# A change to a kernel

A Trainium2 kernel in raw Bass. Each change is traced through the code before it is run; then its result is given, and at the end why.

## The inputs

From the reference program:

~~~python
kernel_name = 'mk_macaron_d1_jaxref_r8_90a7e0'
_drawn_inputs = setup_inputs
def setup_inputs(seed: int=0):
    np.random.seed(seed)
    _w = jnp.asarray
    def _L0_attn_setup():
        import jax, jax.numpy as jnp
        import numpy as np
        N_HEAD = 16
        EPS = 1e-05
        ROPE_BASE = 10000.0
        key = jax.random.key(seed)
        ks = jax.random.split(key, 6)
        B, T, C = (2, 256, 128)
        s = 0.02
        return {'x': jax.random.normal(ks[0], (B, T, C), dtype=jnp.float32), 'wq': jax.random.normal(ks[1], (C, C), dtype=jnp.float32) * s, 'wk': jax.random.normal(ks[2], (C, C), dtype=jnp.float32) * s, 'wv': jax.random.normal(ks[3], (C, C), dtype=jnp.float32) * s, 'wproj': jax.random.normal(ks[4], (C, C), dtype=jnp.float32) * s, 'g_rms': jnp.ones((C // N_HEAD,), dtype=jnp.float32)}
    _L0_attn_in = _L0_attn_setup()
    def _L0_ffn_setup():
        import jax, jax.numpy as jnp
        import numpy as np
        D_MODEL, D_FF, N_EXP = (128, 512, 8)
        key = jax.random.key(seed)
        ks = jax.random.split(key, 8)
        s = lambda fan_in: 1.0 / np.sqrt(fan_in)
        x = jax.random.normal(ks[0], (4, 256, D_MODEL), dtype=jnp.float32)
        Wr = jax.random.uniform(ks[1], (N_EXP, D_MODEL), jnp.float32, -s(D_MODEL), s(D_MODEL))
        br = jax.random.uniform(ks[2], (N_EXP,), jnp.float32, -s(D_MODEL), s(D_MODEL))
        W1 = jax.random.uniform(ks[3], (N_EXP, D_FF, D_MODEL), jnp.float32, -s(D_MODEL), s(D_MODEL))
        b1 = jax.random.uniform(ks[4], (N_EXP, D_FF), jnp.float32, -s(D_MODEL), s(D_MODEL))
        W2 = jax.random.uniform(ks[5], (N_EXP, D_MODEL, D_FF), jnp.float32, -s(D_FF), s(D_FF))
        b2 = jax.random.uniform(ks[6], (N_EXP, D_MODEL), jnp.float32, -s(D_FF), s(D_FF))
        return {'x': x, 'Wr': Wr, 'br': br, 'W1': W1, 'b1': b1, 'W2': W2, 'b2': b2}
    _L0_ffn_in = _L0_ffn_setup()
    _d = {'L0_attn_x': _L0_attn_in['x'], 'L0_attn_wq': _L0_attn_in['wq'], 'L0_attn_wk': _L0_attn_in['wk'], 'L0_attn_wv': _L0_attn_in['wv'], 'L0_attn_wproj': _L0_attn_in['wproj'], 'L0_attn_g_rms': _L0_attn_in['g_rms'], 'L0_ffn_Wr': _L0_ffn_in['Wr'], 'L0_ffn_br': _L0_ffn_in['br'], 'L0_ffn_W1': _L0_ffn_in['W1'], 'L0_ffn_b1': _L0_ffn_in['b1'], 'L0_ffn_W2': _L0_ffn_in['W2'], 'L0_ffn_b2': _L0_ffn_in['b2']}
    _x0 = _d['L0_attn_x']
    _d['L0_attn_x'] = jax.random.normal(jax.random.fold_in(jax.random.key(seed), 1), (16, 256, 128), dtype=_x0.dtype)
    del _x0
    return _d
def setup_inputs(seed=0):
    import zlib
    import numpy as np
    out = dict(_drawn_inputs(seed))
    spreads = {'L0_attn_g_rms': (1.0, 0.6)}
    factors = {'L0_attn_wq': 6.196, 'L0_attn_wk': 8.0, 'L0_attn_wv': 5.443, 'L0_attn_wproj': 5.307}
    for name, (base, spread) in spreads.items():
        noise = np.random.default_rng([zlib.crc32(name.encode()), seed]).standard_normal(out[name].shape)
        drawn = base * np.exp(spread * noise) if base else spread * noise
        out[name] = jnp.asarray(drawn.astype(out[name].dtype))
    for name, factor in factors.items():
        out[name] = (out[name] * factor).astype(out[name].dtype)
    return out
~~~

## The kernel

This version passes the check below. Parts that the changes do not touch are left out, as marked.

~~~python
import concourse.bass as bass
from concourse import mybir
from contextlib import ExitStack
import numpy as np
P = 128
SEQ_TILES = 2
N_SEQ = 16
N_TILES = N_SEQ * SEQ_TILES
T = SEQ_TILES * P
N_HEAD = 16
HD = P // N_HEAD
N_EXP = 8
D_FF = 512
FC = D_FF // P
EPS = 1e-5
S_TILES = N_TILES + N_EXP - 1
N_PAIR = N_TILES // 2
CH = 4
N_CHUNK = N_TILES // CH
GH = 4
N_GRP = N_HEAD // GH
R_XS = 15
FIRST_XS = 7
R_WS = 3
R_YS = 6
LEAD = 5
SPLIT = 3 * HD
R_QK = 8
R_V = 5
MAX_LEAD = 6
QKT_LEAD = 7
FIRST = -20
GROUPS = (8, 16, N_TILES)
SINGLE, SECOND = GROUPS[0] + N_EXP - 1, GROUPS[1] + N_EXP - 1
TAIL_TILE = S_TILES - 6
RAMP_PE = {22: (-19, -18, -17), 23: (-16,), 24: (-15, -14), 25: (-13,), 26: (-12,), 27: (-11, -10), 29: (-9,), 31: (-8, -7)}
RAMP_ACT = dict(RAMP_PE)
RAMP_DVE = {21: (-20,), 24: (-19, -18, -17, -16), 25: (-15, -14, -13), 27: (-12, -11), 28: (-10,), 29: (-9,), 31: (-8,), 32: (-7,)}
RAMP_POOL = {23: (-20, -19, -18, -17, -16), 25: (-15, -14), 27: (-13, -12), 28: (-11, -10), 32: (-9, -8), 33: (-7,), 34: (-6, -5), 36: (-4,),
# ... lines 40 to 42 left out
RAMP_END = 0
NORM_TILE = {19: 1, 22: 2, 26: 3}
INVERSE_TILE = {20: 1, 23: 2, 27: 3}
HIGH_TILE = {28: 0, 33: 1}
LOW_TILE = 30
GATHERS = {5: 2, 10: 2, 15: 0, 16: 0, 17: 0}
COPY_TILE = {SINGLE + 2: 0, SECOND + 3: 1}
NMAX_TILE = S_TILES - 4
TABLES_TILE = 12
WP_TURN, WP_ROUTER = SINGLE + 1, SINGLE + 2
EARLY_LOADS = {15: (0, 1), 16: (2,), 17: (3,), 18: (4,), 19: (5,), 20: (6,), 21: (7,), 24: (8,), 26: (9,), 28: (10,), 30: (11,),
               32: (12,), 33: (13,), 34: (14,), 35: (15,)}
N_LOT = 1 + N_CHUNK
ROW = P + 3
ROW_STEP = P + 16
CAP = N_TILES * P + P
R_X2 = 15
ROUTE_LOTS = ((0, 12), (12, 20), (20, 26), (26, 32))
LAST_LOT = len(ROUTE_LOTS) - 1
POOL_NORM_AT = {32: 0, 45: 1}
POOL_LOGITS_AT = {35: 0, 48: 1}
NORM_AT = {56: 2}
INVERSE_AT = {34: 0, 47: 1, 57: 2}
LOGITS_AT = {57: 2}
HOT_AT = {37: 0, 49: 1, 57: 2}
PICK_AT = {38: 0, 50: 1, 57: 2}
SEEN_AT = {38: 0, 50: 1, 57: 2}
RANK_AT = {41: 0, 53: 1, 59: 2}
PLACE_AT = {42: 0, 54: 1, 59: 2}
STORE_AT = {43 + j: (j,) for j in range(12)} | {55: (12, 13), 56: (14, 15), 57: (16,), 58: (17, 18), 59: (19,),
                                                60: (20, 21), 61: (22, 23), 62: (24, 25)}
TABLE_AT = 60
FULL = ROUTE_LOTS[LAST_LOT - 1][1] - N_EXP + 1
TAIL = 65
FIRST_ROWS = 3
PAUSE = 352
LONG_PAUSE = 480
STORES_BEHIND = 8
LATE_LOADS = 3
DRAIN_FIRST = {1: (65,)}
DRAIN_SECOND = {2: (66, 67), 3: (68,)}
LAST = {"norm": 3, "inverse": 6, "logits": 4, "rank": 9}
XN_AT = {-20: 0, -16: 1, -10: 2, -8: 3, -2: 4}
GATHER_STEP = [0, 1, 2, 3, 4, 5, 6, 9, 10, 13, 14, 17, 18, 21, 22, 25]
def program(nc, x, wqkvT, wpT, g_rms, wrT, br, w1T, b1, w2T, b2,
            ident, before, ones, expert_rank, tile_start, rope_cos, rope_sin, out):
    F32, F32R, I32, BF16 = mybir.dt.float32, mybir.dt.float32r, mybir.dt.int32, mybir.dt.bfloat16
    ALU, ACT, AX = mybir.AluOpType, mybir.ActivationFunctionType, mybir.AxisListType.X
    ds = bass.ds
    rows = nc.dram_tensor("rows", [N_TILES * P, ROW_STEP], F32).ap()
    slots = nc.dram_tensor("slots", [N_EXP * CAP + P, ROW], F32).ap()
    mid = nc.dram_tensor("mid", [S_TILES * P, P], F32).ap()
    mid_first = nc.dram_tensor("mid_first", [SINGLE * P, P], F32).ap()
    mid_second = nc.dram_tensor("mid_second", [SECOND * P, P], F32).ap()
    x_tiles = x.rearrange("(j p) d -> p j d", p=P)
    row_tiles = rows.rearrange("(j p) d -> p j d", p=P)
    ctx = ExitStack()
    with ctx:
        def sb(name, shape, dt=F32):
            return ctx.enter_context(nc.sbuf_tensor(name, shape, dt))
        def pb(name, shape=(P, 512), dt=F32):
            return ctx.enter_context(nc.psum_tensor(name, list(shape), dt))
        def sem(name):
            return ctx.enter_context(nc.semaphore(name))
        XX = sb("XX", [P, N_TILES, ROW_STEP])
        X, Rstd, NegMr, Id = XX[:, :, 0:P], XX[:, :, P], XX[:, :, P + 1], XX[:, :, P + 2].bitcast(I32)
        XN = sb("XN", [P, 2 * SEQ_TILES, P])
        Sent = sb("Sent", [P, ROW])
        W2 = sb("W2", [P, N_EXP * D_FF])
        B2 = sb("B2", [P, N_EXP * P])
        B1rows = sb("B1rows", [N_EXP * FC, P])
        B1T = sb("B1T", [P, N_EXP * FC])
        Wqkv = sb("Wqkv", [P, 3 * P + N_EXP])
        WrC = Wqkv[:, 2 * P:2 * P + N_EXP]
        Wp = sb("Wp", [P, P + N_EXP])
        WpT = sb("WpT", [P, P])
        Unit = sb("Unit", [P, P])
        Wr = sb("Wr", [P, N_EXP])
        Wr32 = sb("Wr32", [P, 32])
        Br = sb("Br", [P, N_EXP])
        I = sb("I", [P, P])
        Before = sb("Before", [P, P])
# ... lines 125 to 192 left out
        XT = Pt[:].rearrange("p u h c t -> p (u h c t)").rearrange("p (c x) -> p c x", c=N_CHUNK)
# ... lines 194 to 198 left out
        Ys = sb("Ys", [P, R_YS, P])
        QkRaw = sb("QkRaw", [P, 2, SEQ_TILES, 2 * P + N_EXP])
        Vg = sb("Vg", [P, R_V, SEQ_TILES, N_GRP, GH * 32 + HD + 1])
        Sq = sb("Sq", [P, 2, 2, SEQ_TILES, P])
        LgT = Sq[:].rearrange("p u q t d -> p u (q t d)")
        Ss = sb("Ss", [P, 2, SEQ_TILES * 2 * N_HEAD])
        Rr = sb("Rr", [P, 2, SEQ_TILES * 2 * N_HEAD])
# ... lines 206 to 210 left out
        HL = sb("HL", [P, 2, 2, SEQ_TILES, N_HEAD, 4, HD], F32R)
# ... lines 212 to 221 left out
        PS = pb("PS", [P, 8, 512])
# ... lines 223 to 259 left out
        xnT_ready = sem("xnT_ready")
        logits_ps = sem("logits_ps")
        totals_ready = sem("totals_ready")
        after_ready = sem("after_ready")
        counts_ps = sem("counts_ps")
        slots_ready = sem("slots_ready")
        at_col = sem("at_col")
        at_tile = sem("at_tile")
        ids_ready = sem("ids_ready")
        tok_ps = sem("tok_ps")
        tok_ready = sem("tok_ready")
        rows_out = sem("rows_out")
        b1_ps = sem("b1_ps")
        b1_ready = sem("b1_ready")
        b2_ps = sem("b2_ps")
        b2_ready = sem("b2_ready")
        ring_moved = [sem(f"ring_moved{u}") for u in range(R_XS)]
        ws_ready = sem("ws_ready")
        xsT_ps = sem("xsT_ps")
        xsT_ready = sem("xsT_ready")
        bs_ready = sem("bs_ready")
        xb_ready = sem("xb_ready")
        h_ps = sem("h_ps")
        hA_ready = sem("hA_ready")
        hB_ready = sem("hB_ready")
        y_ps = sem("y_ps")
        y_ready = sem("y_ready")
        copied = sem("copied")
        y_kept = [sem(f"y_kept{u}") for u in range(R_YS)]
        mid_in = [None] + [sem(f"mid_in{i}") for i in range(1, N_LOT + 1)]
        lot_stats = sem("lot_stats")
        lot_terms = sem("lot_terms")
        xn_seq = sem("xn_seq")
        filled6 = sem("filled6")
        emptied6 = sem("emptied6")
        filled7 = sem("filled7")
        emptied7 = sem("emptied7")
        qkT_ps = sem("qkT_ps")
        qkT_ready = sem("qkT_ready")
        ss_ready = sem("ss_ready")
        ln_ready = sem("ln_ready")
        rr_ready = sem("rr_ready")
        rot_terms = sem("rot_terms")
        rot_ready = sem("rot_ready")
        rn_ready = sem("rn_ready")
        hi_ready = sem("hi_ready")
        hl_ready = sem("hl_ready")
        max_in = [sem(f"max_in{u}") for u in range(R_QK)]
        smax_ps = sem("smax_ps")
        smax_ready = sem("smax_ready")
        score_ps = sem("score_ps")
        exp_ready = sem("exp_ready")
        rden_ready = sem("rden_ready")
        const_done = sem("const_done")
        paused = sem("paused")
        block = ctx.enter_context(nc.Block())
        N_ALL = N_SEQ * N_GRP
        N_CONST = 20
        END = N_ALL + 5
        LOT = [None, slice(0, 2), slice(2, CH)] + [slice(CH * c, CH * c + CH) for c in range(1, N_CHUNK)]
        LN = [slice(0, N_TILES)] + LOT[1:] + [slice(a, b) for a, b in ROUTE_LOTS]
        STATS_AT = {(-3, 1)[c - 2] if c < 4 else 8 * c - 26: c + 2 for c in range(2, N_CHUNK)}
        ROOT_AT = {(-2, 2)[c - 2]: c + 2 for c in range(2, 4)}
        ROOT_BETWEEN = {8 * c - 22: c + 2 for c in range(4, N_CHUNK)}
        POOL_LOTS = 6
        GATHER_AT = {}
        for j in range(GROUPS[1], N_TILES):
            GATHER_AT.setdefault(GATHER_STEP[j - GROUPS[1]], []).append(j)
        def lot(j):
            return 1 if j < 2 else 2 + j // CH if j >= CH else 2
        B2_BANKS = 0, 1
        TURN_BANKS, LGT_BANKS, LG_BANKS = (0, 1, 4), (2, 3), (6, 5)
        COL_TILES = N_TILES // 4
        HIGH, LOW = ((0, slice(0, 3, 2)), (1, slice(0, 2))), ((0, 1), (1, 2))
        def group(m):
            return 0 <= m < N_ALL
        def seq(n, lead):
            b, r = divmod(n + lead, N_GRP)
            return b if r == 0 and 0 <= b < N_SEQ else -1
        def score_bank(m, pair):
            return 4 if pair else 0 if m % 2 else 2
        def in_pairs(m):
            return not group(m + MAX_LEAD)
        def max_bank(m, pair):
            return 2 if m < MAX_LEAD else 2 * ((m + pair) % 2)
        FILLED, EMPTIED = {6: filled6, 7: filled7}, {6: emptied6, 7: emptied7}
        where, used = {}, {6: 0, 7: 0}
        def use(bank, *key):
            used[bank] += 1
            where[key] = bank, used[bank]
        def late(n):
            return 0 <= n and group(n + QKT_LEAD)
        for n in range(FIRST, END):
# ... lines 353 to 360 left out
            if group(n + QKT_LEAD) and n < 0:
                use(7, "qkT", n + QKT_LEAD)
            for what, lead in (("qkv0", 16), ("qkv1", 14)):
                if seq(n, lead) >= 0:
                    use(7 if swap else 6, what, seq(n, lead))
# ... lines 366 to 368 left out
        def bank_of(*key):
            return where[key][0]
        def filled(*key):
            return FILLED[where[key][0]], where[key][1]
        def emptied(*key):
            return EMPTIED[where[key][0]], where[key][1]
        def free(*key):
            return EMPTIED[where[key][0]], where[key][1] - 1
        def qkT_bank(m):
            return 7 if m < QKT_LEAD else max_bank(m - 1, 0)
        def qkT_turned(m):
            return filled("qkT", m) if m < QKT_LEAD else (qkT_ps, m - QKT_LEAD + 1)
        def qkT_copied(m):
            return emptied("qkT", m) if m < QKT_LEAD else (qkT_ready, m - QKT_LEAD + 1)
        def norm_seq(n, ahead=0):
            b = [b for b in range(N_SEQ) if n == N_GRP * b - (11 if b < 3 else 10) - ahead]
            return b[0] if b else -1
        def rank_bank(i):
            return bank_of("rank", i)
        def xt_bank(n):
            return n % 2 if n < SINGLE else 0
        def y_bank(n):
            return 6 + n % 2 if n < SINGLE else 1
        def tile_expert(k, t):
            return (Exp2I if k and t >= FULL else ExpI)[0:1, t:t + 1]
        def h_bank(n):
            return 4 if tail(n) else 2 + 2 * (n % 2)
        def scattered(t):
            return 16 * (len(range(t % R_X2, S_TILES, R_XS)) + t // R_X2 + 1)
        def relus(n):
            return n - min(max(n - TAIL_TILE, 0), S_TILES - TAIL_TILE)
        def tail(n):
            return TAIL_TILE <= n < S_TILES
        def count(first, n, u):
            return len([t for t in range(first, n + 1) if t % R_YS == u])
        @block.sync
        def _(sp):
# ... lines 406 to 425 left out
            def maxima_rows(b):
                sp.wait_ge(*emptied("nmaxT", b))
                for g in range(N_GRP):
                    sp.dma_start(QkT[SPLIT:P:32, (N_GRP * b + g) % R_QK, 0, :].bitcast(F32),
                                 NmaxT[g:P:32, b % 2, :].bitcast(F32)).then_inc(max_in[(N_GRP * b + g) % R_QK], 16)
# ... lines 431 to 457 left out
            def ring_free(t):
                if t >= R_X2:
                    sp.wait_ge(ring_moved[t % R_X2], scattered(t - R_X2))
            def fetch_tile(t):
                ring_free(t)
                fetch_rows(t, first_row(t))
            def first_row(t):
                return sp.value_load(OffI[0:1, t:t + 1], min_val=0, max_val=N_EXP * CAP)
            def fetch_rows(t, first):
                sp.dma_start(Xs2[:, t % R_X2, :], slots[ds(first, P), :]).then_inc(x2_in[t % R_X2], 16)
# ... lines 468 to 491 left out
        def _(pool):
# ... lines 493 to 523 left out
            def pause(columns=PAUSE):
                if pauses[0]:
                    pool.wait_ge(paused, pauses[0])
                nc.gpsimd.memset(Unread[:, 0:columns], 0.0).then_inc(paused, 1)
                pauses[0] += 1
# ... lines 529 to 537 left out
            def stored(tiles):
                for u in range(R_YS):
                    pool.wait_ge(y_kept[u], 16 * count(0, tiles - 1, u))
# ... lines 541 to 557 left out
            def fetch(j):
                whole, tiles = (mid_first, SINGLE) if j < GROUPS[0] else (mid_second, SECOND) if j < GROUPS[1] else (mid, S_TILES)
                pool.indirect_dma_start(
                    X[:, j, :], None, whole,
                    bass.IndirectOffsetOnAxis(ap=SlotI[:, j:j + 1], axis=0),
                    bounds_check=tiles * P - 1, oob_is_err=False).then_inc(mid_in[lot(j)], 16)
                pause()
            pool_norms = list(range(POOL_LOTS, N_LOT + 1)) + [N_LOT + 1 + i for i in (*POOL_NORM_AT.values(), LAST_LOT)]
            pool_logits = [*POOL_LOGITS_AT.values(), LAST_LOT]
            def lot_layernorm(i):
                r = LN[i]
                pt, ps = nc.gpsimd.tensor_tensor, nc.gpsimd.tensor_scalar
                done = 3 * pool_norms.index(i)
                if i <= N_LOT:
                    pool.wait_ge(lot_stats, i)
                else:
                    pool.wait_ge(stats_done, N_CHUNK + r.stop // SEQ_TILES)
                pt(Dm[:, r], St[:, r, 1], St[:, r, 4], ALU.subtract)
                pt(Mean[:, r], St[:, r, 1], St[:, r, 4], ALU.add)
                pt(Var[:, r], St[:, r, 2], St[:, r, 5], ALU.add).then_inc(lot_terms, 1)
                pool.wait_ge(lot_terms, done + 1)
                pt(Dm[:, r], Dm[:, r], Dm[:, r], ALU.mult).then_inc(lot_terms, 1)
                ps(Mean[:, r], Mean[:, r], 0.5, None, ALU.mult)
                ps(Var[:, r], Var[:, r], 1.0 / P, EPS, ALU.mult, ALU.add)
                pool.wait_ge(lot_terms, done + 2)
                ps(Dm[:, r], Dm[:, r], 0.25, None, ALU.mult).then_inc(lot_terms, 1)
                pool.wait_ge(lot_terms, done + 3)
                pt(Var[:, r], Var[:, r], Dm[:, r], ALU.add).then_inc(ln_var, 1)
            def rope(b, tt):
                u = b % 2
                pool.wait_ge(*emptied(f"qkv{tt}", b))
                if b >= 2:
                    pool.wait_ge(rn_ready, b - 1)
                if b >= 1:
                    pool.wait_ge(rot_ready, SEQ_TILES * (b - 1) + tt + 1)
                heads = QkRaw[:, u, tt, 0:2 * P].rearrange("p (q h d) -> p q h d", q=2, d=HD)
                nc.gpsimd.tensor_tensor(Rot[:, u, :, tt, :].rearrange("p q (h d) -> p q h d", d=HD), heads,
                                        RopeA[:, tt].unsqueeze(2).to_broadcast([P, 2, N_HEAD, HD]), ALU.mult)
                half = HD // 2
                swapped = RotB[:, :, tt, :].rearrange("p q (h d) -> p q h d", d=HD)
                for a, c in ((0, half), (half, 0)):
                    last = nc.gpsimd.tensor_tensor(swapped[:, :, :, a:a + half], heads[:, :, :, c:c + half],
                                                   RopeB[:, tt, :, a:a + half].unsqueeze(2).to_broadcast([P, 2, N_HEAD, half]),
                                                   ALU.mult)
                last.then_inc(rot_terms, 1)
                if tt == 1:
                    j = SEQ_TILES * b
                    pool.wait_ge(std_ready, lot(j))
                    nc.gpsimd.tensor_tensor(Lg[:, j:j + SEQ_TILES, :], QkRaw[:, u, :, 2 * P:2 * P + N_EXP],
                                            Std[:, j:j + SEQ_TILES].unsqueeze(2).to_broadcast([P, SEQ_TILES, N_EXP]),
                                            ALU.mult).then_inc(logit_in, 1)
                pool.wait_ge(rot_terms, 2 * b + tt + 1)
                nc.gpsimd.tensor_tensor(Rot[:, u, :, tt, :], Rot[:, u, :, tt, :], RotB[:, :, tt, :], ALU.add).then_inc(rot_ready, 1)
            def split(b):
                u = b % 2
                pool.wait_ge(rn_ready, b + 1)
                pool.wait_ge(hl_ready, b)
                if b >= 2:
                    pool.wait_ge(*qkT_turned(N_GRP * (b - 2) + N_GRP - 1))
                n = SEQ_TILES * N_HEAD
                if b >= len(HIGH_TILE):
                    for qk, slots in HIGH:
                        hl = HL[:, u, qk].rearrange("p t h s d -> p (t h) s d")
                        last = nc.gpsimd.tensor_tensor(hl[:, :, slots, :],
                                                       Rn[:, u, n * qk:n * qk + n].unsqueeze(2).to_broadcast([P, n, 2, HD]),
                                                       Zero[:].unsqueeze(1).unsqueeze(1).to_broadcast([P, n, 2, HD]), ALU.add)
                    last.then_inc(hi_ready, 1)
                pool.wait_ge(hi_ready, b + 1)
                for qk, lo in LOW:
                    hl = HL[:, u, qk].rearrange("p t h s d -> p (t h) s d")
                    last = nc.gpsimd.tensor_tensor(hl[:, :, lo, :], Rn[:, u, n * qk:n * qk + n],
                                                   hl[:, :, 0, :].bitcast(F32), ALU.subtract)
                last.then_inc(hl_ready, 1)
            def lot_logits(i):
                r = slice(*ROUTE_LOTS[i])
                shape = [P, r.stop - r.start, N_EXP]
                pool.wait_ge(ln_rstd, N_LOT + 2 + i)
                nc.gpsimd.tensor_tensor(NegMr[:, r], Mean[:, r], Rstd[:, r], ALU.mult).then_inc(lg_terms, 1)
                pool.wait_ge(*emptied("proj", r.stop // SEQ_TILES - 1))
                nc.gpsimd.tensor_tensor(Lg[:, r], Lg[:, r], Rstd[:, r].unsqueeze(2).to_broadcast(shape), ALU.mult).then_inc(lg_terms, 1)
                pool.wait_ge(lg_terms, 2 * pool_logits.index(i) + 2)
                nc.gpsimd.tensor_scalar(NegMr[:, r], NegMr[:, r], -1.0, None, ALU.mult).then_inc(ln_shift, 1)
                nc.gpsimd.tensor_tensor(Lg[:, r], Lg[:, r], Br[:].unsqueeze(1).to_broadcast(shape), ALU.add).then_inc(lg_ready, 1)
            def step(n):
                if STATS_AT.get(n - 1, 0) >= POOL_LOTS:
# ... lines 643 to 694 left out
        def _(pe):
            def turn_chunk(c):
                pe.wait_ge(x_in[c], 16)
                if c >= len(TURN_BANKS):
                    pe.wait_ge(xnT_ready, c - len(TURN_BANKS) + 1)
                for u in range(CH):
                    last = nc.tensor.transpose(PS[:, TURN_BANKS[c % len(TURN_BANKS)], u * P:(u + 1) * P], X[:, CH * c + u, :], I[:])
                last.then_inc(xnT_ps, 1)
            def logits(r):
                pe.wait_ge(xnT_ready, CH * (r + 1))
                for i in range(CH):
                    last = nc.tensor.matmul(PS[32 * i:32 * i + 32, LGT_BANKS[r], :], Wr32[:], XT[:, CH * r + i, :],
                                            start=True, stop=True)
                last.then_inc(lgT_ps, 1)
            def turn_logits(r):
                pe.wait_ge(lgT_ready, r + 1)
                for u in range(CH):
                    last = nc.tensor.transpose(PS[:, LG_BANKS[r], u * P:(u + 1) * P], LgT[:, r, u * P:(u + 1) * P], I[:])
                last.then_inc(logits_ps, 1)
# ... lines 714 to 724 left out
            def rank(i):
# ... lines 726 to 731 left out
                last = nc.tensor.matmul(PS[:, bank, N_EXP:2 * N_EXP], Ones[:], Run[:, i, :], start=True, stop=True)
                last.then_inc(filled("rank", i)[0], 1)
            def invert():
                pe.wait_ge(ids_ready, 2)
# ... lines 736 to 810 left out
            def fill_const(count):
                for _ in range(count):
                    nc.tensor.matmul(PS[:, 7, :], Col[:, :, 0], Col[:].rearrange("p c i -> p (c i)").unsqueeze(1).to_broadcast([P, 2, 2 * P]),
                                     start=True, stop=True)
            def project_qkv(b, tt):
                if tt == 0:
                    pe.wait_ge(*emptied("turn", N_GRP * b - 17))
                pe.wait_ge(*free(f"qkv{tt}", b))
                nc.tensor.matmul(PS[:, bank_of(f"qkv{tt}", b), 0:3 * P + N_EXP], XnT[:, b % 2, tt * P:(tt + 1) * P], Wqkv[:],
                                 start=True, stop=True).then_inc(filled(f"qkv{tt}", b)[0], 1)
            def qk_transpose(m):
                b, g = divmod(m, N_GRP)
# ... lines 823 to 828 left out
                else:
                    pe.wait_ge(*free("qkT", m))
                for qk in range(2):
                    for tt in range(SEQ_TILES):
                        v = HL[:, u, qk, tt, heads].bitcast(F32).rearrange("p h s d -> p (h s d)")
                        last = nc.tensor.transpose(PS[:, qkT_bank(m), qk * T + tt * P:qk * T + (tt + 1) * P], v, I[:])
                last.then_inc(qkT_turned(m)[0], 1)
            def max_scores(m, pair):
# ... lines 837 to 854 left out
            def max_transpose(b):
                pe.wait_ge(smax_ready, 2 * N_GRP * (b + 1))
                for tt in range(SEQ_TILES):
                    last = nc.tensor.transpose(PS[:, bank_of("nmaxT", b), tt * P:(tt + 1) * P], Smax[:, b % 2, tt, :], I[:])
                last.then_inc(filled("nmaxT", b)[0], 1)
            def scores(m):
                b, g = divmod(m, N_GRP)
# ... lines 862 to 896 left out
            def y_transpose(b):
                pe.wait_ge(*emptied("yu", 2 * b + 1))
                for tt in range(SEQ_TILES):
                    for p in range(2):
                        at = (2 * tt + p) * P
                        last = nc.tensor.transpose(PS[:, bank_of("yb", b), at:at + P], YuT[:, (2 * b + p) % N_GRP, tt * P:(tt + 1) * P], I[:])
                last.then_inc(filled("yb", b)[0], 1)
            def turn(n):
                b, c = seq(n, -7), seq(n, 17)
                if c == 0:
                    pe.wait_ge(wpr_ready, 1)
                if b >= 0:
                    pe.wait_ge(*emptied("yb", b))
                    for tt in range(SEQ_TILES):
                        last = nc.tensor.transpose(PS[:, 7, tt * P:(tt + 1) * P], Yn[:, tt, :], I[:])
# ... lines 912 to 916 left out
            def project(b):
                pe.wait_ge(*emptied("turn", N_GRP * b + 7))
                for tt in range(SEQ_TILES):
                    last = nc.tensor.matmul(PS[:, bank_of("proj", b), tt * (P + N_EXP):(tt + 1) * (P + N_EXP)], YnT[:, tt * P:(tt + 1) * P], Wp[:],
                                            start=True, stop=True)
                last.then_inc(filled("proj", b)[0], 1)
            def wp_turn():
                pe.wait_ge(wp_in, 16 * N_HEAD)
                pe.wait_ge(y_ready, SINGLE)
                nc.tensor.transpose(PS[:, 7, 0:P], Wp[:, 0:P], I[:]).then_inc(wpT_ps, 1)
            def wp_router():
                pe.wait_ge(rope_in, 16 * 5)
                pe.wait_ge(wr_centred, 2)
                pe.wait_ge(wpT_ready, 1)
                nc.tensor.matmul(PS[:, 7, P:P + N_EXP], WpT[:], WrC, start=True, stop=True).then_inc(wpr_ps, 1)
# ... lines 932 to 1002 left out
        def _(act):
            def copy(dst, src):
                return nc.scalar.activation(dst, src, ACT.Copy)
# ... lines 1006 to 1013 left out
            def chunk_copy(c):
                act.wait_ge(xnT_ps, c + 1)
                copy(XT[:, c, :], PS[:, TURN_BANKS[c % len(TURN_BANKS)], :]).then_inc(xnT_ready, 1)
            def logits_copy(r):
                act.wait_ge(lgT_ps, r + 1)
                copy(LgT[:, r, :], PS[:, LGT_BANKS[r], :]).then_inc(lgT_ready, 1)
            def ids():
                act.wait_ge(at_tile, 1)
                act.wait_ge(const_done, N_CONST)
                nc.scalar.activation(Ids[:, :, 1, :, :], AtTile[:], ACT.Copy, scale=Row[:, 0:1]).then_inc(ids_ready, 1)
            def experts(k):
                K0 = k * S_TILES
                def x_evacuate(t):
                    n = K0 + t
                    act.wait_ge(xsT_ps, n + 1)
                    if n >= 2:
                        act.wait_ge(h_ps, n - 1)
                    copy(XsT[:, n % 2, :], PS[:, xt_bank(n), 0:P]).then_inc(xsT_ready, 1)
# ... lines 1032 to 1041 left out
                def w_copy(t):
                    n = K0 + t
                    e = act.value_load(tile_expert(k, t), min_val=0, max_val=N_EXP - 1)
                    if n >= R_WS:
                        act.wait_ge(h_ps, n - R_WS + 1)
                    copy(Ws[:, n % R_WS, :], W1[:, ds(e * D_FF, D_FF)]).then_inc(ws_ready, 1)
                def begin():
                    act.wait_ge(slots_ready, k + 1)
                    act.wait_ge(w1_in, 16 * 2)
                    for t in range(R_WS):
                        w_copy(t)
# ... lines 1053 to 1080 left out
                                step(n)
                            if t in HIGH_TILE:
                                high(HIGH_TILE[t])
                return begin, run
            def exps(m, pair):
                act.wait_ge(score_ps, 2 * m + pair + 1)
                if pair == 0 and m == 0:
                    act.wait_ge(y_ready, S_TILES)
                nc.scalar.activation(Pt[:, m % 2, 2 * pair:2 * pair + 2, :, :].rearrange("p h c t -> p (h c t)"),
                                     PS[:, score_bank(m, pair):score_bank(m, pair) + 2, :].rearrange("p h t -> p (h t)"),
                                     ACT.Exp, bias=1.0).then_inc(exp_ready, 1)
            def yu_copy(j):
                b = j // 2
                act.wait_ge(*filled("yu", j))
                if b >= 2:
                    act.wait_ge(*filled("yb", b - 2))
                copy(YuT[:, j % N_GRP, :], PS[:, 6, 0:T]).then_inc(emptied6, 1)
            def max_copy(b):
                act.wait_ge(*filled("nmaxT", b))
                if b >= 2:
                    act.wait_ge(score_ps, 2 * N_GRP * (b - 1))
                nc.scalar.activation(NmaxT[:, b % 2, :], PS[:, bank_of("nmaxT", b), 0:T], ACT.Copy, bias=-1.0, scale=-1.0).then_inc(emptied("nmaxT", b)[0], 1)
            def turn_copy(n):
                b, c = seq(n, -7), seq(n, 17)
                act.wait_ge(*filled("turn", n))
                if b >= 0:
                    last = copy(YnT[:], PS[:, 7, 0:T])
                if c >= 0:
                    if c >= 2:
                        act.wait_ge(*filled("qkv1", c - 2))
                    last = copy(XnT[:, c % 2, 0:T], PS[:, 7, T:2 * T])
                last.then_inc(emptied7, 1)
            def qkv_square(b, tt):
                act.wait_ge(*filled(f"qkv{tt}", b))
                if b >= 2:
                    act.wait_ge(ss_ready, b - 1)
                qk = PS[:, bank_of(f"qkv{tt}", b), 0:2 * P].rearrange("p (q d) -> p q d", q=2)
                nc.scalar.activation(Sq[:, b % 2, :, tt, :], qk, ACT.Square)
            def qkv_copy(b, tt):
                if b >= 2:
                    act.wait_ge(rot_ready, 2 * (b - 2) + 2)
                if b >= R_V:
                    act.wait_ge(*filled("yu", 2 * (b - R_V) + 1))
                copy(QkRaw[:, b % 2, tt, :], PS[:, bank_of(f"qkv{tt}", b), 0:2 * P + N_EXP])
                copy(Vg[:, b % R_V, tt, :, 0:GH * 32].rearrange("p k (h r) -> p k h r", r=32)[:, :, :, 0:HD],
                     PS[:, bank_of(f"qkv{tt}", b), 2 * P + N_EXP:3 * P + N_EXP].rearrange("p (k h d) -> p k h d", k=N_GRP, d=HD)).then_inc(emptied(f"qkv{tt}", b)[0], 1)
            def qkT_copy(m):
                act.wait_ge(*qkT_turned(m))
                if m >= R_QK:
                    act.wait_ge(score_ps, 2 * (m - R_QK + 1))
                copy(QkT[:, m % R_QK].rearrange("p q t -> p (q t)"), PS[:, qkT_bank(m), :]).then_inc(qkT_copied(m)[0], 1)
            def inverse_root(b):
                u = b % 2
                act.wait_ge(ss_ready, b + 1)
                if b >= 2:
                    act.wait_ge(rn_ready, b - 1)
                nc.scalar.activation(Rr[:, u], Ss[:, u], ACT.Ln, scale=1.0 / HD, bias=Eps[:, 0:1]).then_inc(ln_ready, 1)
                act.wait_ge(ln_ready, b + 1)
                nc.scalar.activation(Rr[:, u], Rr[:, u], ACT.Exp, scale=-0.5).then_inc(rr_ready, 1)
            def first_copy(n):
                if seq(n, 16) >= 0:
                    qkv_square(seq(n, 16), 0)
                    qkv_copy(seq(n, 16), 0)
            def second_square(n):
                if seq(n, 14) >= 0:
                    qkv_square(seq(n, 14), 1)
            def second_copy(n):
                if seq(n, 14) >= 0:
                    qkv_copy(seq(n, 14), 1)
            def small_copy(n):
                if seq(n, 2) >= 0:
                    max_copy(seq(n, 2))
                if ("turn", n) in where:
                    turn_copy(n)
            def high(b):
                u, n = b % 2, SEQ_TILES * N_HEAD
                act.wait_ge(rn_ready, b + 1)
                for qk, slots in HIGH:
                    hl = HL[:, u, qk].rearrange("p t h s d -> p (t h) s d")
                    last = copy(hl[:, :, slots, :], Rn[:, u, n * qk:n * qk + n].unsqueeze(2).to_broadcast([P, n, 2, HD]))
                last.then_inc(hi_ready, 1)
            def step(n):
                if group(n):
                    exps(n, 0)
                if late(n - 1):
                    second_copy(n - 1)
                if not late(n):
                    small_copy(n)
                if n in ROOT_BETWEEN:
                    inverse_deviation(ROOT_BETWEEN[n])
                if group(n):
                    exps(n, 1)
                if group(n - 1) and n % 2 == 0:
                    yu_copy(n // 2 - 1)
                if group(n + QKT_LEAD):
                    qkT_copy(n + QKT_LEAD)
                if late(n):
                    first_copy(n)
                    second_square(n)
                    small_copy(n)
                if n in ROOT_AT:
                    inverse_deviation(ROOT_AT[n])
                if norm_seq(n, 1) >= 0:
                    inverse_root(norm_seq(n, 1))
# ... lines 1185 to 1217 left out
        def _(dve):
            def link(ins):
                links[0] += 1
                ins.then_inc(step_done, 1)
                dve.wait_ge(step_done, links[0])
            links = [0]
            tt_, ts_ = nc.vector.tensor_tensor, nc.vector.tensor_scalar
            def stats(r, done):
                for j in range(r.start, r.stop):
                    last = nc.vector.bn_stats(St[:, j, :], X[:, j, :])
                last.then_inc(done, 1)
# ... lines 1229 to 1237 left out
            def variance(i):
                r = LN[i]
                ts_(Mean[:, r], Mean[:, r], 0.5, None, ALU.mult)
                link(tt_(Dm[:, r], Dm[:, r], Dm[:, r], ALU.mult))
                link(nc.vector.scalar_tensor_tensor(out=Var[:, r], in0=Dm[:, r], scalar=P / 4.0, in1=Var[:, r],
                                                    op0=ALU.mult, op1=ALU.add))
                ts_(Var[:, r], Var[:, r], 1.0 / P, EPS, ALU.mult, ALU.add).then_inc(ln_var, 1)
            def layernorm(i):
                moments(i)
                variance(i)
            def row_shift(i):
                r = slice(*ROUTE_LOTS[i - 1]) if i else slice(0, N_TILES)
                dve.wait_ge(ln_rstd, N_LOT + 1 + i if i else 1)
                nc.vector.scalar_tensor_tensor(out=NegMr[:, r], in0=Mean[:, r], scalar=-1.0, in1=Rstd[:, r],
                                               op0=ALU.mult, op1=ALU.mult).then_inc(ln_shift, 1)
            def scaled_logits(r, logits):
                shape = [P, r.stop - r.start, N_EXP]
                link(tt_(Lg[:, r], logits, Rstd[:, r].unsqueeze(2).to_broadcast(shape), ALU.mult))
                link(tt_(Lg[:, r], Lg[:, r], Br[:].unsqueeze(1).to_broadcast(shape), ALU.add))
            def one_hot(r):
                shape = [P, r.stop - r.start, N_EXP]
                over_experts = lambda a: a.unsqueeze(2).to_broadcast(shape)
                ranks = Rank[:].unsqueeze(1).to_broadcast(shape)
                link(nc.vector.tensor_reduce(Mx[:, r], Lg[:, r], AX, ALU.max))
                link(tt_(Hot[:, r], Lg[:, r], over_experts(Mx[:, r]), ALU.is_ge))
                link(tt_(Lg[:, r], Hot[:, r], ranks, ALU.mult))
            def pick(r):
                shape = [P, r.stop - r.start, N_EXP]
                over_experts = lambda a: a.unsqueeze(2).to_broadcast(shape)
                ranks = Rank[:].unsqueeze(1).to_broadcast(shape)
                link(nc.vector.tensor_reduce(Mx[:, r], Lg[:, r], AX, ALU.max))
                link(tt_(Hot[:, r], ranks, over_experts(Mx[:, r]), ALU.is_equal))
            def seen(r):
                for e in range(N_EXP):
                    last = nc.vector.tensor_tensor_scan(Seen[:, r, e], OneCol[:, r], Hot[:, r, e], 0.0, ALU.mult, ALU.add)
                return last
# ... lines 1274 to 1292 left out
            def whole_tiles(counts, up):
                shift = P.bit_length() - 1
                link(ts_(PadI[:], counts, float(P - 1 if up else 0), None, ALU.add))
                link(ts_(PadI[:], PadI[:], shift, shift, ALU.logical_shift_right, ALU.logical_shift_left))
                link(nc.vector.tensor_copy(Pad[:], PadI[:]))
            def ends():
                link(nc.vector.tensor_tensor_scan(End[:], OneCol[:, 0:N_EXP], Pad[:], 0.0, ALU.mult, ALU.add))
            def tile_experts(a, b, into):
                shape = [P, b - a, N_EXP]
                link(tt_(ExpC[:, a:b], End[:].unsqueeze(1).to_broadcast(shape),
                         Start[:, 0:b - a].unsqueeze(2).to_broadcast(shape), ALU.is_le))
                link(nc.vector.tensor_reduce(ExpF[:, a:b], ExpC[:, a:b], AX, ALU.add))
                return ts_(into[:, a:b], ExpF[:, a:b], float(N_EXP - 1), None, ALU.min)
            def tile_offsets(a, b):
                shape = [P, b - a, N_EXP]
                link(tt_(ExpC[:, a:b], ExpC[:, a:b], Gap[:].unsqueeze(1).to_broadcast(shape), ALU.mult))
                link(nc.vector.tensor_reduce(OffF[:, a:b], ExpC[:, a:b], AX, ALU.add))
                link(tt_(OffF[:, a:b], OffF[:, a:b], Start[:, 0:b - a], ALU.add))
            def lot_logits(i):
                r = slice(*ROUTE_LOTS[i])
                row_shift(i + 1)
                dve.wait_ge(*emptied("proj", r.stop // SEQ_TILES - 1))
                scaled_logits(r, Lg[:, r])
            def lot_seen(i):
# ... lines 1317 to 1323 left out
            def lot_take(i):
                rank = PS[:, rank_bank(i), 0:2 * N_EXP]
                dve.wait_ge(*filled("rank", i))
                if i == len(ROUTE_LOTS) - 1:
                    tt_(SentI[:], rank[:, N_EXP:2 * N_EXP], Region[:], ALU.add).then_inc(sent_ready, 1)
                if i:
                    link(nc.vector.tensor_copy(Counts[:], rank[:, N_EXP:2 * N_EXP]))
                nc.vector.scalar_tensor_tensor(out=Base[:], in0=rank[:, 0:N_EXP], scalar=-1.0, in1=Region[:],
                                               op0=ALU.add, op1=ALU.add).then_inc(emptied("rank", i)[0], 1)
            def lot_place(i):
                dve.wait_ge(*emptied("rank", i))
                slot_numbers(slice(*ROUTE_LOTS[i])).then_inc(lot_ready, 1)
            def full_table():
# ... lines 1337 to 1385 left out
                def pairs(v):
                    return v.rearrange("p (b i) -> p b i", i=2).unsqueeze(2)
# ... lines 1388 to 1476 left out
                        if t == WP_ROUTER:
                            dve.wait_ge(wpr_ps, 1)
                            nc.vector.tensor_copy(Wp[:, P:P + N_EXP], PS[:, 7, P:P + N_EXP]).then_inc(wpr_ready, 1)
                        if t in NORM_TILE:
                            reload(NORM_TILE[t])
                            layernorm(NORM_TILE[t])
                        for n in RAMP_DVE.get(t, ()):
                            step(n)
                        if t == LOW_TILE:
                            low(0)
            def reload(i):
                dve.wait_ge(mid_in[i], 16 * (LOT[i].stop - LOT[i].start))
                stats(LOT[i], lot_stats)
            def rope_tables():
                half = HD // 2
                dve.wait_ge(rope_in, 16 * 5)
                for qk in range(2):
                    scale = HD ** -0.5 if qk == 0 else 1.0
                    for a, c in ((0, half), (half, 0)):
                        wide = [P, SEQ_TILES, half]
                        g_same = G8[:, a:a + half].unsqueeze(1).to_broadcast(wide)
                        g_swap = G8[:, c:c + half].unsqueeze(1).to_broadcast(wide)
                        nc.vector.scalar_tensor_tensor(out=RopeA[:, :, qk, a:a + half], in0=Cos[:, :, a:a + half],
                                                       scalar=scale, in1=g_same, op0=ALU.mult, op1=ALU.mult)
                        last = nc.vector.scalar_tensor_tensor(out=RopeB[:, :, qk, a:a + half], in0=Sin[:, :, a:a + half],
                                                              scalar=scale, in1=g_swap, op0=ALU.mult, op1=ALU.mult)
                last.then_inc(tables_ready, 1)
                dve.wait_ge(tables_ready, 1)
            def xn(b):
                dve.wait_ge(ln_rstd, lot(SEQ_TILES * b) + 1)
                if b >= 2:
                    dve.wait_ge(*filled("turn", N_GRP * (b - 2) - 17))
                for j in range(SEQ_TILES * b, SEQ_TILES * (b + 1)):
                    last = nc.vector.scalar_tensor_tensor(out=XN[:, j % (2 * SEQ_TILES), :], in0=X[:, j, :], scalar=Mean[:, j:j + 1],
                                                          in1=Rstd[:, j:j + 1].to_broadcast([P, P]),
                                                          op0=ALU.subtract, op1=ALU.mult)
                last.then_inc(xn_seq, 1)
            def sums(b):
                u = b % 2
                dve.wait_ge(*emptied("qkv1", b))
                if b >= 2:
                    dve.wait_ge(rr_ready, b - 1)
                nc.vector.tensor_reduce(Ss[:, u], Sq[:, u].rearrange("p q t (h d) -> p (q t h) d", d=HD),
                                        AX, ALU.add).then_inc(ss_ready, 1)
            def normalise(b):
                u = b % 2
                dve.wait_ge(rr_ready, b + 1)
                dve.wait_ge(rot_ready, SEQ_TILES * (b + 1))
                if b >= 2:
                    dve.wait_ge(hl_ready, b - 1)
                n = SEQ_TILES * 2 * N_HEAD
                tt_(Rn[:, u], Rot[:, u].rearrange("p q t (h d) -> p (q t h) d", d=HD),
                    Rr[:, u].unsqueeze(2).to_broadcast([P, n, HD]), ALU.mult).then_inc(rn_ready, 1)
            def low(b):
                u, n = b % 2, SEQ_TILES * N_HEAD
                dve.wait_ge(hi_ready, b + 1)
                for qk, lo in LOW:
                    hl = HL[:, u, qk].rearrange("p t h s d -> p (t h) s d")
                    last = tt_(hl[:, :, lo, :], Rn[:, u, n * qk:n * qk + n], hl[:, :, 0, :].bitcast(F32), ALU.subtract)
                last.then_inc(hl_ready, 1)
            def maxima(m, pair):
                b, g = divmod(m, N_GRP)
                dve.wait_ge(smax_ps, 2 * m + pair + 1)
                if b >= 2:
                    dve.wait_ge(*filled("nmaxT", b - 2))
                at = 64 * pair + g
                nc.vector.tensor_reduce(Smax[:, b % 2, :, at:at + 33:32].rearrange("p t h -> p h t"),
                                        PS[:, max_bank(m, pair):max_bank(m, pair) + 2, :].rearrange("p h (t s) -> p h t s", s=T),
                                        AX, ALU.max).then_inc(smax_ready, 1)
            def y_normalise(b):
                dve.wait_ge(*filled("yb", b))
                yb = PS[:, 7, :].rearrange("p (n r) -> p n r", r=32)[:, :, 0:2 * (HD + 1)].rearrange("p n (j r) -> p n j r", j=2)
                nc.vector.reciprocal(Rden[:], yb[:, :, :, HD]).then_inc(rden_ready, 1)
                dve.wait_ge(rden_ready, b + 1)
                if b >= 1:
                    dve.wait_ge(*filled("turn", N_GRP * (b - 1) + 7))
                tt_(Yn[:].rearrange("p t (n j d) -> p (t n) j d", j=2, d=HD), yb[:, :, :, 0:HD],
                    Rden[:].unsqueeze(3).to_broadcast([P, SEQ_TILES * N_HEAD // 2, 2, HD]), ALU.mult)\
                    .then_inc(emptied7, 1)
            def residual(b):
                dve.wait_ge(*filled("proj", b))
                xs = X[:, SEQ_TILES * b:SEQ_TILES * (b + 1), :]
                ps = PS[:, bank_of("proj", b), 0:SEQ_TILES * (P + N_EXP)].rearrange("p (t d) -> p t d", d=P + N_EXP)
                lg = Lg[:, SEQ_TILES * b:SEQ_TILES * (b + 1), :]
                dve.wait_ge(logit_in, b + 1)
                tt_(xs, ps[:, :, 0:P], xs, ALU.add)
                tt_(lg, ps[:, :, P:P + N_EXP], lg, ALU.add).then_inc(emptied("proj", b)[0], 1)
            def residual_stats(b):
                dve.wait_ge(*emptied("proj", b))
                stats(slice(SEQ_TILES * b, SEQ_TILES * b + SEQ_TILES), stats_done)
            def small_take(n):
                if seq(n, -5) >= 0:
                    y_normalise(seq(n, -5))
                if seq(n, -8) >= 0:
                    residual(seq(n, -8))
                    if not late(n + 1):
                        residual_stats(seq(n, -8))
            def step(n):
                if n in RANK_AT:
                    lot_take(RANK_AT[n])
                if group(n + MAX_LEAD) and n >= 0:
                    maxima(n + MAX_LEAD, 0)
                if not late(n):
                    small_take(n)
                if late(n) and seq(n - 1, -8) >= 0:
                    residual_stats(seq(n - 1, -8))
                if group(n + MAX_LEAD):
                    maxima(n + MAX_LEAD, 1)
                if n < 0:
                    if n in XN_AT:
                        xn(XN_AT[n])
                elif seq(n, 20) >= 0:
                    xn(seq(n, 20))
                if late(n):
                    small_take(n)
                if n in STATS_AT:
                    reload(STATS_AT[n])
                    if STATS_AT[n] < POOL_LOTS:
                        layernorm(STATS_AT[n])
                if seq(n, 13) >= 0:
                    sums(seq(n, 13))
                if n in PLACE_AT:
                    lot_place(PLACE_AT[n])
                if n in NORM_AT:
                    layernorm(N_LOT + 1 + NORM_AT[n])
                if n in LOGITS_AT:
                    lot_logits(LOGITS_AT[n])
                if n in HOT_AT:
                    if HOT_AT[n] < len(POOL_LOGITS_AT):
                        dve.wait_ge(lg_ready, HOT_AT[n] + 1)
                    one_hot(slice(*ROUTE_LOTS[HOT_AT[n]]))
                if n in PICK_AT:
                    pick(slice(*ROUTE_LOTS[PICK_AT[n]]))
                if n in SEEN_AT:
                    lot_seen(SEEN_AT[n])
                if norm_seq(n) >= 0:
                    normalise(norm_seq(n))
                if n == TABLE_AT:
                    full_table()
            def last_lot(t, place):
                i = LAST_LOT
                r = slice(*ROUTE_LOTS[i])
                tiles = slice(FULL, S_TILES)
                shape, wide = [P, r.stop - r.start, N_EXP], [P, S_TILES - FULL, N_EXP]
                ranks = Rank[:].unsqueeze(1).to_broadcast(shape)
                largest = Mx[:, r].unsqueeze(2).to_broadcast(shape)
                rank = PS[:, rank_bank(i), 0:2 * N_EXP]
                shift = P.bit_length() - 1
                def settled():
                    dve.wait_ge(step_done, links[0])
                def mark(ins):
                    links[0] += 1
                    ins.then_inc(step_done, 1)
                if (t, place) == (7, 0):
                    dve.wait_ge(lg_ready, len(POOL_LOGITS_AT) + 1)
                    mark(nc.vector.tensor_reduce(Mx[:, r], Lg[:, r], AX, ALU.max))
                if (t, place) == (7, 1):
                    settled()
                    mark(tt_(Hot[:, r], Lg[:, r], largest, ALU.is_ge))
                if (t, place) == (7, 2):
                    settled()
# ... lines 1638 to 1655 left out
                if (t, place) == (9, 0):
                    dve.wait_ge(*filled("rank", i))
                    tt_(SentI[:], rank[:, N_EXP:2 * N_EXP], Region[:], ALU.add).then_inc(sent_ready, 1)
                    mark(nc.vector.tensor_copy(Counts[:], rank[:, N_EXP:2 * N_EXP]))
                    nc.vector.scalar_tensor_tensor(out=Base[:], in0=rank[:, 0:N_EXP], scalar=-1.0, in1=Region[:],
                                                   op0=ALU.add, op1=ALU.add).then_inc(emptied("rank", i)[0], 1)
                if (t, place) == (9, 1):
                    dve.wait_ge(*emptied("rank", i))
                    mark(tt_(Place[:, r], Seen[:, r], Base[:].unsqueeze(1).to_broadcast(shape), ALU.add))
                if (t, place) == (9, 2):
# ... lines 1666 to 1730 left out
def kernel(**inputs):
    import concourse.bacc as bacc
    from concourse.bass_utils import run_bass_kernel_spmd
    def lay(a):
        return np.ascontiguousarray(a)
# ... lines 1736 to 1738 left out
    def bf16(v):
        import ml_dtypes
        return v.astype(ml_dtypes.bfloat16).astype(np.float32).reshape(SEQ_TILES, P, HD // 2).transpose(1, 0, 2)
    cos, sin = bf16(np.cos(freqs)), bf16(np.sin(freqs))
    row = np.arange(P)
    arrays = {
# ... lines 1745 to 1757 left out
        "expert_rank": np.tile(N_EXP - np.arange(N_EXP, dtype=np.float32), (P, 1)),
# ... lines 1759 to 1763 left out
    args = [nc.dram_tensor(n, v.shape, mybir.dt.from_np(v.dtype), kind="ExternalInput").ap() for n, v in arrays.items()]
    out = nc.dram_tensor("out", (N_TILES * P, P), mybir.dt.float32, kind="ExternalOutput").ap()
# ... lines 1766 to 1769 left out
~~~

## The check

Each version is built for the chip and then run in the instruction-level simulator with its race detector on. The run must end, and the outputs must be finite and agree with the reference within bounds. A version can fail by a data race, a semaphore race, a deadlock, NaN or inf, wrong values, a read of memory that it has not written, or a refusal by the build. The simulator fills memory that was never written with NaN and refuses most reads of bytes that still belong to an earlier tile.

## Change 1, to the kernel above

~~~diff
--- before.py
+++ after.py
@@ -82,6 +82,7 @@
 DRAIN_FIRST = {1: (65,)}
 DRAIN_SECOND = {2: (66, 67), 3: (68,)}
 LAST = {"norm": 3, "inverse": 6, "logits": 4, "rank": 9}
+ACT_SQUARES = 4
 XN_AT = {-20: 0, -16: 1, -10: 2, -8: 3, -2: 4}
 GATHER_STEP = [0, 1, 2, 3, 4, 5, 6, 9, 10, 13, 14, 17, 18, 21, 22, 25]
 def program(nc, x, wqkvT, wpT, g_rms, wrT, br, w1T, b1, w2T, b2,
@@ -296,6 +297,7 @@
         emptied7 = sem("emptied7")
         qkT_ps = sem("qkT_ps")
         qkT_ready = sem("qkT_ready")
+        sq_ready = sem("sq_ready")
         ss_ready = sem("ss_ready")
         ln_ready = sem("ln_ready")
         rr_ready = sem("rr_ready")
@@ -600,6 +602,10 @@
                                                    RopeB[:, tt, :, a:a + half].unsqueeze(2).to_broadcast([P, 2, N_HEAD, half]),
                                                    ALU.mult)
                 last.then_inc(rot_terms, 1)
+                if b >= ACT_SQUARES:
+                    pool.wait_ge(ss_ready, b - 1)
+                    qk = QkRaw[:, u, tt, 0:2 * P].rearrange("p (q d) -> p q d", q=2)
+                    nc.gpsimd.tensor_tensor(Sq[:, u, :, tt, :], qk, qk, ALU.mult).then_inc(sq_ready, 1)
                 if tt == 1:
                     j = SEQ_TILES * b
                     pool.wait_ge(std_ready, lot(j))
@@ -1117,6 +1123,8 @@
                 qk = PS[:, bank_of(f"qkv{tt}", b), 0:2 * P].rearrange("p (q d) -> p q d", q=2)
                 nc.scalar.activation(Sq[:, b % 2, :, tt, :], qk, ACT.Square)
             def qkv_copy(b, tt):
+                if b >= ACT_SQUARES:
+                    act.wait_ge(*filled(f"qkv{tt}", b))
                 if b >= 2:
                     act.wait_ge(rot_ready, 2 * (b - 2) + 2)
                 if b >= R_V:
@@ -1139,10 +1147,11 @@
                 nc.scalar.activation(Rr[:, u], Rr[:, u], ACT.Exp, scale=-0.5).then_inc(rr_ready, 1)
             def first_copy(n):
                 if seq(n, 16) >= 0:
-                    qkv_square(seq(n, 16), 0)
+                    if seq(n, 16) < ACT_SQUARES:
+                        qkv_square(seq(n, 16), 0)
                     qkv_copy(seq(n, 16), 0)
             def second_square(n):
-                if seq(n, 14) >= 0:
+                if 0 <= seq(n, 14) < ACT_SQUARES:
                     qkv_square(seq(n, 14), 1)
             def second_copy(n):
                 if seq(n, 14) >= 0:
@@ -1513,7 +1522,10 @@
                 last.then_inc(xn_seq, 1)
             def sums(b):
                 u = b % 2
-                dve.wait_ge(*emptied("qkv1", b))
+                if b < ACT_SQUARES:
+                    dve.wait_ge(*emptied("qkv1", b))
+                else:
+                    dve.wait_ge(sq_ready, SEQ_TILES * (b - ACT_SQUARES + 1))
                 if b >= 2:
                     dve.wait_ge(rr_ready, b - 1)
                 nc.vector.tensor_reduce(Ss[:, u], Sq[:, u].rearrange("p q t (h d) -> p (q t h) d", d=HD),
@@ -1593,8 +1605,10 @@
                     reload(STATS_AT[n])
                     if STATS_AT[n] < POOL_LOTS:
                         layernorm(STATS_AT[n])
-                if seq(n, 13) >= 0:
+                if 0 <= seq(n, 13) < ACT_SQUARES:
                     sums(seq(n, 13))
+                if seq(n, 12) >= ACT_SQUARES:
+                    sums(seq(n, 12))
                 if n in PLACE_AT:
                     lot_place(PLACE_AT[n])
                 if n in NORM_AT:
~~~

### Trace

1. The hunks in order.
 - `ACT_SQUARES = 4`: a new constant.
 - `sq_ready`: a new semaphore.
 - Pool `rope(b, tt)`: for b >= 4, a wait on `ss_ready`, then a product from `QkRaw[:, u, tt, 0:256]` into `Sq[:, u, :, tt, :]`, with an increment of `sq_ready`.
 - ACT `qkv_copy`: for b >= 4, a wait on `filled(qkv)`.
 - ACT `first_copy`, `second_square`: `qkv_square` is limited to b < 4.
 - DVE `sums`: for b >= 4 it waits on `sq_ready` in place of `emptied("qkv1", b)`.
 - DVE `step`: `sums(b)` for b >= 4 moves from n = 4b-13 to n = 4b-12.

2. Operand legality. `QkRaw` is `[P, 2, SEQ_TILES, 2*P + N_EXP]`, so the slice 0:256 split as `(q d)` with q=2 is [128, 2, 128]. `Sq[:, u, :, tt, :]` from `[P, 2, 2, SEQ_TILES, P]` is also [128, 2, 128]. Both are F32 in SBUF. The Trainium skill (PSUM) bars GpSimd from PSUM; the new instruction reads the SBUF copy and not bank 6/7. The values equal those that `ACT.Square` took from PSUM, because `qkv_copy` copies columns 0:2*P+N_EXP unscaled into F32. Legal, with unchanged meaning.

3. Is `QkRaw` written before the Pool square reads it? `rope` starts with `pool.wait_ge(*emptied(f"qkv{tt}", b))`, and that increment rides on the second copy of `qkv_copy(b, tt)`, behind the QkRaw copy on ACT's FIFO. The earlier `Rot` product reads the same bytes under the same wait. The read is ordered.

4. Can ACT overwrite `QkRaw[:, u, tt]` while the square still reads? The next writer is `qkv_copy(b+2, tt)`, which waits `rot_ready >= 2b + 2`. That count is reached by the last add of `rope(b, 1)`, issued after both squares of b. Each Q7 core takes Pool instructions in its own order, and the add completes only when all eight cores have signalled, so every core has finished its share of the square by then. The stale-read warning concerns reads of partitions written by another core; the square is partition-local, so it does not apply. For b=4: the copy for b=6 waits `rot_ready` 10, and 2*5 = 10 is reached by `rope(4, 1)`. Closed.

5. Can the Pool overwrite `Sq` before DVE reduced the older half? The half u = b%2 was last used by b-2. `sums(b-2)` is the (b-1)th increment of `ss_ready`, and the Pool waits `ss_ready, b - 1`.
 - b=4: it waits 3, given by `sums(2)`, which itself waited `emptied("qkv1", 2)`. Both ACT squares of sequence 2 precede that increment in ACT's FIFO, so the old write is ordered too.
 - b=5: it waits 4, given by `sums(3)`, in the same way.
 - b=15: it waits 14, given by `sums(13)`.
 The alias `LgT` belongs to the router start-up, and sequences 0 to 3 have overwritten those bytes since. No overlap remains.

6. Does `sums` see both halves? `sq_ready` rises once per `rope` call with b >= 4. The wait `SEQ_TILES * (b - ACT_SQUARES + 1)` is 2 for b=4, 4 for b=5, 24 for b=15. The calls go tt=0 then tt=1: `rot_terms` is awaited at `2 * b + tt + 1`, which numbers the calls in that order. 12 sequences give 24 increments. Only the Pool increments, nothing clears it, and no other wait uses it, so each threshold can only be met by the two squares of that sequence and those before. No semaphore race.

7. Does ACT lose a wait? For b >= 4 the removed `qkv_square` carried `act.wait_ge(*filled(f"qkv{tt}", b))` and `ss_ready`. The first is re-added at the head of `qkv_copy`, before its PSUM reads. The second protected only `Sq`, and the Pool now holds it. For b < 4 the square still runs first, so `filled` is still waited. Trip n=0: `seq(0,16)` = 4, `late(0)` true, so `first_copy` skips the square and copies. Trip n=2: `seq(2,14)` = 4, no square; `second_copy(2)` runs at ACT step 3 with its own wait. Last: b=15, n=46, `late(46)` holds as 53 < 64, and the copy comes at step 47. Increments of `emptied` stay on the same instructions, so bank counts are unchanged. Callers for negative n lie in left-out lines, but they can reach only b <= 3, as b=4 first appears at n=0.

8. DVE's old wait on `emptied("qkv1", b)`: did something else lean on it? The replacement comes from a Pool instruction that itself waited for the same `emptied`, so DVE gets at least the same order. Closed.

9. Trips of `sums`. b=0..3 run at n = -13, -9, -5, -1. At n=3 `seq(3,13)` = 4 is now excluded, and at n=0 `seq(0,12)` = 3 is excluded by `>= ACT_SQUARES`. b=4 runs at n=4 and b=15 at n=48. Each sequence is reduced once, in order, so `ss_ready` numbering holds.

10. Does the later `sums` stop ACT? `norm_seq(n, 1)` puts `inverse_root(b)` for b >= 3 at ACT step 4b-11, awaiting `ss_ready >= b + 1`; DVE gives it in step 4b-12. For b=4: ACT 5, DVE 4. Before this point in step 4 DVE needs `smax_ps` for `maxima(10, ·)`, resting on `qkT_copy(10)` at ACT step 3, and `xn(6)`, resting on lot 5 (`ROOT_AT` step 2). At n = 8, 12, ... `residual` also precedes `sums`; its projection needs `emptied("turn", 4b'+7)`, which is ACT step n-1. None needs ACT beyond `inverse_root` at step n+1. `normalise(b)` at DVE 4b-10 follows. No cycle in the printed lines.

11. Does the Pool stop DVE? `sums(b)` now needs `rope(b, 1)` as far as its square. That call needs `second_copy` at ACT step 4b-13, which stands before `qkT_copy(4b-6)` in that step, and DVE has already consumed that result in `maxima(4b-6, ·)` at step 4b-12. It also needs `rn_ready` b-1 (DVE 4b-18) and `ss_ready` b-1 (DVE 4b-20). The `std_ready` wait comes after the square. The exact Pool step of `rope` is left out; it had to complete before `normalise` two DVE steps later already.

12. Pool work that might sit in front. `lot_layernorm` at Pool steps 7, 15, ... needs DVE stats at 6, 14, ..., which lie before the sums at 8, 16. `POOL_NORM_AT` 45 needs `residual_stats(9)` at DVE 45, so `rope(14, 1)` must stand before it in Pool order while DVE is at 44; step 4b-13 or 4b-12 (43 or 44) meets that, though the line is unseen. `POOL_LOGITS_AT` 48 needs ACT step 47, ahead of `inverse_root(15)` at ACT 49. `STORE_AT` from 43 rests on `lot_place(0)` at DVE 42. No printed cycle.

13. Weighing. The riskiest new access is the Pool write into `Sq`, closed by `pool.wait_ge(ss_ready, b - 1)`; the new read of `QkRaw` is closed by `rot_ready` on the following add. The open residue is a deadlock from the unseen place of `rope` in the Pool step, possible but not shown by any printed line. The forecast is a pass.

Verdict before the run: it passes the check (chance of passing: 88 in 100).

### Result

The version passed the check. It also gave the right result on a Trainium2 chip.

## Why change 1 passed

A near version failed with a data race:

~~~text
PsumBankConflict: PSUM bank conflict (core 0): Activation READ(PS) and the earlier PE WRITE(PS) both use PSUM bank 7, partitions 0-31, and nothing orders them: the earlier instruction is PE instruction #635 and engine Activation is only synchronized with PE instructions through #634.
Prior Instruction I-4794 :  PE Matmult wait:S[emptied7]>=13 out=[dt.float32@PS_set+3584:[[4096, 128], [1, 392]]] in=[dt.float32@Wqkv_set:[[392, 128], [1, 392]], dt.float32@XnT_set:[[512, 128], [1, 128]]] start_tensor_calc=True stop_tensor_calc=True tile_size=(128, 128) tile_position=(0, 0)  update:S[filled7]++1
[cut]
~~~

From that version to this one:

~~~diff
--- before.py
+++ after.py
@@ -1124,4 +1124,6 @@
                 nc.scalar.activation(Sq[:, b % 2, :, tt, :], qk, ACT.Square)
             def qkv_copy(b, tt):
+                if b >= ACT_SQUARES:
+                    act.wait_ge(*filled(f"qkv{tt}", b))
                 if b >= 2:
                     act.wait_ge(rot_ready, 2 * (b - 2) + 2)
~~~

The easiest break is in moving the squares off ACT. `qkv_square` opened with `act.wait_ge(*filled(f"qkv{tt}", b))`, and ACT's FIFO let the following `qkv_copy` read the same PSUM bank under that wait. Once `qkv_square` runs only for b < 4, later copies no longer have that wait in front of them; `qkv_copy` now has it under `if b >= ACT_SQUARES:`.

The near version lacks exactly those two lines. Its message names an ACT read of `PS` against PE instruction #635, with ACT synchronized only through #634. The PE write starts at 3584 = 7 × 512, so bank 7; it has 392 = 3 × 128 + 8 columns, moving operand `Wqkv`, and increments `filled7`: `project_qkv`. The reader is likely the first copy in `qkv_copy`; the message does not name it. The remaining waits, `rot_ready` and the `yu` fill, do not cover this projection.

The deciding rule is in the message and the Trainium skill's PSUM page: two engines on one bank and quadrant must be ordered. Before the change, the square's wait protected these copies. The near version on a chip: not run.

The moved squares are ordered too: `ss_ready` guards `Sq`, `sq_ready` guards `sums`, and `rot_ready` guards `QkRaw`.

The trace in hindsight. The forecast was right. Step 7 decided it: it listed the wait lost with `qkv_square` and found it again at the head of `qkv_copy`. Steps 4 to 6 closed the new Pool accesses with counts that recompute.

Step 11 is false in two places. "`rn_ready` b-1 (DVE 4b-18)" fails at b=4: `normalise(2)` runs at 4·2 - 11 = -3, not -2. "`ss_ready` b-1 (DVE 4b-20)" fails at b=4 and b=5: `sums(2)` runs at -5, not -4, and `sums(3)` at -1, not 0. All are earlier, so its conclusion stands. Step 10 has the same slip: it places `inverse_root(b)` for b >= 3 and says DVE gives its count in step 4b-12, but at b=3 `sums(3)` stays at -1, not 0; this is earlier too, so that conclusion also stands.

Steps 11 and 12 leaned on the unprinted place of `rope` in the Pool step. The completed runs settle that deadlock doubt for this version.

To carry over. When work moves off an engine, list every wait inside the removed call and check which later instructions on that engine relied on it through queue order, here the PSUM copies behind `qkv_square`.
